# Choice of the tiles repeated through the tensor engine, and the slots of the layer-0 sum and accumulate work

A Trainium2 kernel in raw Bass, reviewed for correctness before it was run.

## The reference

~~~python
import numpy as np
import jax
import jax.numpy as jnp
def _softmax(x, axis=-1):
    return jax.nn.softmax(x, axis=axis)
def _gelu(x):
    return jax.nn.gelu(x, approximate=True)
def _silu(x):
    return jax.nn.silu(x)
def _sigmoid(x):
    return jax.nn.sigmoid(x)
def _layernorm(x, axis=-1, eps=1e-05):
    m = jnp.mean(x, axis=axis, keepdims=True)
    v = jnp.var(x, axis=axis, keepdims=True)
    return (x - m) / jnp.sqrt(v + eps)
def _scatter_add(tgt, idx, src, axis=0):
    return tgt.at[idx].add(src)
def _segment_sum(src, seg, n):
    return jax.ops.segment_sum(src, seg, n)
kernel_name = 'mk_dlrm_tower_d1_rec_r8_18cb6b'
def setup_inputs(seed: int=0):
    np.random.seed(seed)
    _w = jnp.asarray
    def _rec_inputs():
        import jax
        import jax.numpy as jnp
        _tk = jax.random.key(seed)
        dense_ctx = jax.random.normal(jax.random.fold_in(_tk, 190), (2048, 16), jnp.float32)
        ids = jnp.stack([jax.random.randint(jax.random.fold_in(_tk, 200 + f), (2048,), 0, v, jnp.int32) for f, v in enumerate([125000, 12500, 1000, 1000, 12500, 1250, 125000, 12500, 1000, 1250, 1250, 1000, 1250, 1250, 1250, 125000, 1000, 125000, 1250, 12500, 12500, 1000, 1000, 12500, 125000, 12500, 1250, 1250, 1000, 125000, 1000, 12500])], axis=1)
        tbl_0 = 0.05 * jax.random.normal(jax.random.fold_in(_tk, 500 + 0), (125000, 16), jnp.float32)
        tbl_1 = 0.05 * jax.random.normal(jax.random.fold_in(_tk, 500 + 1), (12500, 16), jnp.float32)
        tbl_2 = 0.05 * jax.random.normal(jax.random.fold_in(_tk, 500 + 2), (1000, 16), jnp.float32)
        tbl_3 = 0.05 * jax.random.normal(jax.random.fold_in(_tk, 500 + 3), (1000, 16), jnp.float32)
        tbl_4 = 0.05 * jax.random.normal(jax.random.fold_in(_tk, 500 + 4), (12500, 16), jnp.float32)
        tbl_5 = 0.05 * jax.random.normal(jax.random.fold_in(_tk, 500 + 5), (1250, 16), jnp.float32)
        tbl_6 = 0.05 * jax.random.normal(jax.random.fold_in(_tk, 500 + 6), (125000, 16), jnp.float32)
        tbl_7 = 0.05 * jax.random.normal(jax.random.fold_in(_tk, 500 + 7), (12500, 16), jnp.float32)
        tbl_8 = 0.05 * jax.random.normal(jax.random.fold_in(_tk, 500 + 8), (1000, 16), jnp.float32)
        tbl_9 = 0.05 * jax.random.normal(jax.random.fold_in(_tk, 500 + 9), (1250, 16), jnp.float32)
        tbl_10 = 0.05 * jax.random.normal(jax.random.fold_in(_tk, 500 + 10), (1250, 16), jnp.float32)
        tbl_11 = 0.05 * jax.random.normal(jax.random.fold_in(_tk, 500 + 11), (1000, 16), jnp.float32)
        tbl_12 = 0.05 * jax.random.normal(jax.random.fold_in(_tk, 500 + 12), (1250, 16), jnp.float32)
        tbl_13 = 0.05 * jax.random.normal(jax.random.fold_in(_tk, 500 + 13), (1250, 16), jnp.float32)
        tbl_14 = 0.05 * jax.random.normal(jax.random.fold_in(_tk, 500 + 14), (1250, 16), jnp.float32)
        tbl_15 = 0.05 * jax.random.normal(jax.random.fold_in(_tk, 500 + 15), (125000, 16), jnp.float32)
        tbl_16 = 0.05 * jax.random.normal(jax.random.fold_in(_tk, 500 + 16), (1000, 16), jnp.float32)
        tbl_17 = 0.05 * jax.random.normal(jax.random.fold_in(_tk, 500 + 17), (125000, 16), jnp.float32)
        tbl_18 = 0.05 * jax.random.normal(jax.random.fold_in(_tk, 500 + 18), (1250, 16), jnp.float32)
        tbl_19 = 0.05 * jax.random.normal(jax.random.fold_in(_tk, 500 + 19), (12500, 16), jnp.float32)
        tbl_20 = 0.05 * jax.random.normal(jax.random.fold_in(_tk, 500 + 20), (12500, 16), jnp.float32)
        tbl_21 = 0.05 * jax.random.normal(jax.random.fold_in(_tk, 500 + 21), (1000, 16), jnp.float32)
        tbl_22 = 0.05 * jax.random.normal(jax.random.fold_in(_tk, 500 + 22), (1000, 16), jnp.float32)
        tbl_23 = 0.05 * jax.random.normal(jax.random.fold_in(_tk, 500 + 23), (12500, 16), jnp.float32)
        tbl_24 = 0.05 * jax.random.normal(jax.random.fold_in(_tk, 500 + 24), (125000, 16), jnp.float32)
        tbl_25 = 0.05 * jax.random.normal(jax.random.fold_in(_tk, 500 + 25), (12500, 16), jnp.float32)
        tbl_26 = 0.05 * jax.random.normal(jax.random.fold_in(_tk, 500 + 26), (1250, 16), jnp.float32)
        tbl_27 = 0.05 * jax.random.normal(jax.random.fold_in(_tk, 500 + 27), (1250, 16), jnp.float32)
        tbl_28 = 0.05 * jax.random.normal(jax.random.fold_in(_tk, 500 + 28), (1000, 16), jnp.float32)
        tbl_29 = 0.05 * jax.random.normal(jax.random.fold_in(_tk, 500 + 29), (125000, 16), jnp.float32)
        tbl_30 = 0.05 * jax.random.normal(jax.random.fold_in(_tk, 500 + 30), (1000, 16), jnp.float32)
        tbl_31 = 0.05 * jax.random.normal(jax.random.fold_in(_tk, 500 + 31), (12500, 16), jnp.float32)
        _rk = jax.random.fold_in(_tk, 7)
        W_top1 = 0.0693375 * jax.random.normal(jax.random.fold_in(_tk, 801), (208, 512), jnp.float32)
        W_top2 = 0.0441942 * jax.random.normal(jax.random.fold_in(_tk, 802), (512, 256), jnp.float32)
        W_top3 = 0.0625 * jax.random.normal(jax.random.fold_in(_tk, 803), (256, 1), jnp.float32)
        b_top1 = jnp.zeros((512,), jnp.float32)
        b_top2 = jnp.zeros((256,), jnp.float32)
        return (dense_ctx, ids, tbl_0, tbl_1, tbl_2, tbl_3, tbl_4, tbl_5, tbl_6, tbl_7, tbl_8, tbl_9, tbl_10, tbl_11, tbl_12, tbl_13, tbl_14, tbl_15, tbl_16, tbl_17, tbl_18, tbl_19, tbl_20, tbl_21, tbl_22, tbl_23, tbl_24, tbl_25, tbl_26, tbl_27, tbl_28, tbl_29, tbl_30, tbl_31, W_top1, b_top1, W_top2, b_top2, W_top3)
    dense_ctx, ids, tbl_0, tbl_1, tbl_2, tbl_3, tbl_4, tbl_5, tbl_6, tbl_7, tbl_8, tbl_9, tbl_10, tbl_11, tbl_12, tbl_13, tbl_14, tbl_15, tbl_16, tbl_17, tbl_18, tbl_19, tbl_20, tbl_21, tbl_22, tbl_23, tbl_24, tbl_25, tbl_26, tbl_27, tbl_28, tbl_29, tbl_30, tbl_31, W_top1, b_top1, W_top2, b_top2, W_top3 = _rec_inputs()
    def _L0_rec_setup():
        import jax, jax.numpy as jnp
        import numpy as np
        B, M, D = (2048, 32, 16)
        LAYERS = [64, 64, 64]
        key = jax.random.key(seed)
        ks = jax.random.split(key, 4)
        inp = {'embeddings': jax.random.normal(ks[0], (B, M, D), dtype=jnp.float32)}
        hk_1 = M
        for i, hk in enumerate(LAYERS):
            scale = (2.0 / (M * hk_1 + hk)) ** 0.5
            inp[f'W{i}'] = jax.random.normal(ks[i + 1], (M, hk_1, hk), dtype=jnp.float32) * scale
            hk_1 = hk
        return inp
    _L0_rec_all = _L0_rec_setup()
    _L0_rec_in = {k: v for k, v in _L0_rec_all.items() if k in ('W0', 'W1', 'W2')}
    del _L0_rec_all
    return {'dense_ctx': dense_ctx, 'ids': ids, 'tbl_0': tbl_0, 'tbl_1': tbl_1, 'tbl_2': tbl_2, 'tbl_3': tbl_3, 'tbl_4': tbl_4, 'tbl_5': tbl_5, 'tbl_6': tbl_6, 'tbl_7': tbl_7, 'tbl_8': tbl_8, 'tbl_9': tbl_9, 'tbl_10': tbl_10, 'tbl_11': tbl_11, 'tbl_12': tbl_12, 'tbl_13': tbl_13, 'tbl_14': tbl_14, 'tbl_15': tbl_15, 'tbl_16': tbl_16, 'tbl_17': tbl_17, 'tbl_18': tbl_18, 'tbl_19': tbl_19, 'tbl_20': tbl_20, 'tbl_21': tbl_21, 'tbl_22': tbl_22, 'tbl_23': tbl_23, 'tbl_24': tbl_24, 'tbl_25': tbl_25, 'tbl_26': tbl_26, 'tbl_27': tbl_27, 'tbl_28': tbl_28, 'tbl_29': tbl_29, 'tbl_30': tbl_30, 'tbl_31': tbl_31, 'W_top1': W_top1, 'b_top1': b_top1, 'W_top2': W_top2, 'b_top2': b_top2, 'W_top3': W_top3, 'L0_rec_W0': _L0_rec_in['W0'], 'L0_rec_W1': _L0_rec_in['W1'], 'L0_rec_W2': _L0_rec_in['W2']}
def reference(dense_ctx, ids, tbl_0, tbl_1, tbl_2, tbl_3, tbl_4, tbl_5, tbl_6, tbl_7, tbl_8, tbl_9, tbl_10, tbl_11, tbl_12, tbl_13, tbl_14, tbl_15, tbl_16, tbl_17, tbl_18, tbl_19, tbl_20, tbl_21, tbl_22, tbl_23, tbl_24, tbl_25, tbl_26, tbl_27, tbl_28, tbl_29, tbl_30, tbl_31, W_top1, b_top1, W_top2, b_top2, W_top3, L0_rec_W0, L0_rec_W1, L0_rec_W2):
    import jax
    import jax.numpy as jnp
    def _L0_rec_ref(embeddings, W0, W1, W2):
        import jax, jax.numpy as jnp
        import numpy as np
        B, M, D = (2048, 32, 16)
        LAYERS = [64, 64, 64]
        x0 = embeddings
        xk = x0
        outs = []
        for W in (W0, W1, W2):
            xk = jax.nn.relu(jnp.einsum('bmd,bhd,mhk->bkd', x0, xk, W))
            outs.append(jnp.sum(xk, axis=2))
        return jnp.concatenate(outs, axis=1)
    e = jnp.stack([tbl_0[ids[:, 0]], tbl_1[ids[:, 1]], tbl_2[ids[:, 2]], tbl_3[ids[:, 3]], tbl_4[ids[:, 4]], tbl_5[ids[:, 5]], tbl_6[ids[:, 6]], tbl_7[ids[:, 7]], tbl_8[ids[:, 8]], tbl_9[ids[:, 9]], tbl_10[ids[:, 10]], tbl_11[ids[:, 11]], tbl_12[ids[:, 12]], tbl_13[ids[:, 13]], tbl_14[ids[:, 14]], tbl_15[ids[:, 15]], tbl_16[ids[:, 16]], tbl_17[ids[:, 17]], tbl_18[ids[:, 18]], tbl_19[ids[:, 19]], tbl_20[ids[:, 20]], tbl_21[ids[:, 21]], tbl_22[ids[:, 22]], tbl_23[ids[:, 23]], tbl_24[ids[:, 24]], tbl_25[ids[:, 25]], tbl_26[ids[:, 26]], tbl_27[ids[:, 27]], tbl_28[ids[:, 28]], tbl_29[ids[:, 29]], tbl_30[ids[:, 30]], tbl_31[ids[:, 31]]], axis=1)
    z = _L0_rec_ref(e, L0_rec_W0, L0_rec_W1, L0_rec_W2)
    z = z.reshape(z.shape[0], -1)
    h = jnp.concatenate([z, dense_ctx], axis=1)
    h = jnp.maximum(h @ W_top1 + b_top1, 0.0)
    h = jnp.maximum(h @ W_top2 + b_top2, 0.0)
    y = h @ W_top3
    return y
_drawn_inputs = setup_inputs
def setup_inputs(seed=0):
    import zlib
    import numpy as np
    out = dict(_drawn_inputs(seed))
    spreads = {'b_top1': (0.0, 2.0), 'b_top2': (0.0, 0.8)}
    factors = {'tbl_0': 8.0,
     'tbl_1': 8.0,
     'tbl_2': 8.0,
     'tbl_3': 8.0,
     'tbl_4': 8.0,
     'tbl_5': 8.0,
     'tbl_6': 8.0,
     'tbl_7': 8.0,
     'tbl_8': 8.0,
     'tbl_9': 8.0,
     'tbl_10': 8.0,
     'tbl_11': 8.0,
     'tbl_12': 8.0,
     'tbl_13': 8.0,
     'tbl_14': 8.0,
     'tbl_15': 8.0,
     'tbl_16': 8.0,
     'tbl_17': 8.0,
     'tbl_18': 8.0,
     'tbl_19': 8.0,
     'tbl_20': 8.0,
     'tbl_21': 8.0,
     'tbl_22': 8.0,
     'tbl_23': 8.0,
     'tbl_24': 8.0,
     'tbl_25': 8.0,
     'tbl_26': 8.0,
     'tbl_27': 8.0,
     'tbl_28': 8.0,
     'tbl_29': 8.0,
     'tbl_30': 8.0,
     'tbl_31': 8.0,
     'L0_rec_W0': 3.395,
     'L0_rec_W1': 8.0,
     'L0_rec_W2': 8.0,
     'dense_ctx': 7.29}
    for name, (base, spread) in spreads.items():
        noise = np.random.default_rng([zlib.crc32(name.encode()), seed]).standard_normal(out[name].shape)
        drawn = base * np.exp(spread * noise) if base else spread * noise
        out[name] = jnp.asarray(drawn.astype(out[name].dtype))
    for name, factor in factors.items():
        out[name] = (out[name] * factor).astype(out[name].dtype)
    return out
~~~

## The kernel before

This version passed the check below.

~~~python
from contextlib import ExitStack
import concourse.bass as bass
import numpy as np
from concourse import mybir
FP32 = mybir.dt.float32
F32R = mybir.dt.float32r
I32 = mybir.dt.int32
U32 = mybir.dt.uint32
ACT = mybir.ActivationFunctionType
ALU = mybir.AluOpType
B, M, D, K = 2048, 32, 16, 64
NB = 128
BT = B // NB
BLK = 512
PAIRS = B * D // (2 * BLK)
H1, H2 = 512, 256
ND = 16
SHIFT_TILES = 5
NT = M * K // 128
DOUBLE = 8
SINGLE = NT - DOUBLE
PRODS = 4
BEHIND, AHEAD = 3, 4
REPEATED = list(range(6, NT, 3))
COPIED = [t for t in range(NT) if t not in REPEATED]
MLP = 3
STEP0, UNROLL, LOOPS = 3, 4, 6
FOLD = 128 * (SHIFT_TILES - 1) + M
LAST = PAIRS
LEAD = 4
SEQUENCE = {1: list(range(NT)), 2: list(range(DOUBLE, NT)) + list(range(DOUBLE))}
ORDER = ([(1, t) for t in SEQUENCE[1][:LEAD]]
         + [x for a, b in zip(SEQUENCE[2][:NT - LEAD], SEQUENCE[1][LEAD:]) for x in ((2, a), (1, b))]
         + [(2, t) for t in SEQUENCE[2][NT - LEAD:]])
SLOTS = len(ORDER)
ROWS_SLOT = {p - AHEAD: p for p, (layer, t) in enumerate(ORDER) if layer == 1 and t in REPEATED}
PREP_SLOT = 1
SQ_SLOT = {5: 0, 8: 1, 11: 2, 17: 3, 23: 4}
L0_SLOT = {8: 0, 12: 1, 16: 2, 21: 3, 26: 4}
SPLIT_HIGH_SLOT, SPLIT_LOW_SLOT = 22, 25
DENSE_SLOT = 20
MLP1_SLOT = {28: (0, 1, 2, 3)}
MLP2_SLOT, MLP3_SLOT = 31, 5
X3_SLOT, X1_SLOT, X2_SLOT = 3, 27, 31
USES = len(REPEATED) + SHIFT_TILES + 1
USES_BEFORE = SHIFT_TILES + 1
def is_int(x):
    return isinstance(x, int)
def within(x, low, high):
    return not is_int(x) or low <= x <= high
class Step:
    def __init__(self, c, k):
        self.c, self.k = c, k
        self.s = UNROLL * c + (STEP0 + k)
        self.b = 2 * c + (STEP0 + k) // 2
        self.odd = (STEP0 + k) % 2
        evens = self.b + self.odd
        if is_int(self.s):
            self.event = 1 + 2 * max(self.b - 1, 0) + max(evens - 2, 0)
        else:
            self.event = 1 + 2 * (self.b - 1) + (evens - 2)
        self.use = USES * self.s + USES_BEFORE
        self.use_parity = (USES * (STEP0 + k) + USES_BEFORE) % 2
    def uses(self, slot):
        n = 0
        for t in range(slot + 1):
            found = []
            if t in ROWS_SLOT and self.unit(ROWS_SLOT[t]):
                found.append(("rows", self.unit(ROWS_SLOT[t])))
            if t in SQ_SLOT and within(self.s, 0, PAIRS - 2):
                found.append(("sums", SQ_SLOT[t]))
            if t == PREP_SLOT and within(self.s, 0, PAIRS - 2):
                found.append(("prep", None))
            n += len(found)
        n -= len(found)
        return [(kind, what, self.use + n + i, (self.use_parity + n + i) % 2)
                for i, (kind, what) in enumerate(found)]
    def use_of(self, kind, slot):
        return [index for k, _, index, _ in self.uses(slot) if k == kind][0]
    def of_parity(self, d):
        return self.c + ((STEP0 + self.k) // 2 + d) // 2 + 1
    def pair_parity(self, d):
        return (STEP0 + self.k + d) % 2
    def tile_parity(self, d=0):
        return ((STEP0 + self.k + d) // 2) % 2
    def at(self, d):
        if is_int(self.s):
            return peeled(self.s + d) if 0 <= self.s + d <= LAST else None
        return Step(self.c, self.k + d)
    def has(self, layer):
        return within(self.s, 0, PAIRS - 1) if layer == 1 else within(self.s, 1, LAST)
    def unit(self, pos):
        d, pos = pos // SLOTS, pos % SLOTS
        step = self.at(d) if d else self
        return Unit(step, pos) if step and step.has(ORDER[pos][0]) else None
class Unit:
    def __init__(self, step, pos):
        self.step, self.pos = step, pos
        self.layer, self.tile = ORDER[pos]
        d = 0 if self.layer == 1 else -1
        self.pair, self.pp = step.s + d, step.pair_parity(d)
        self.first = self.tile == SEQUENCE[self.layer][0]
        self.last = self.tile == SEQUENCE[self.layer][-1]
        s = step.s
        before = sum(step.has(layer) for layer, _ in ORDER[:pos])
        self.index = (0 if is_int(s) and s == 0 else 2 * NT * s - NT) + before
        self.buf = before % PRODS
        self.place = self.tile - DOUBLE if self.tile >= DOUBLE else SINGLE + DOUBLE * self.pp + self.tile
def peeled(s):
    return Step((s - STEP0) // UNROLL, (s - STEP0) % UNROLL)
def run_steps(eng, one_step):
    for s in range(STEP0):
        one_step(None, peeled(s))
    with eng.Fori(0, LOOPS) as c:
        for k in range(UNROLL):
            one_step(c, Step(c, k))
    for s in range(STEP0 + UNROLL * LOOPS, LAST + 1):
        one_step(None, peeled(s))
def tower(nc, dense, ids, tables, w_top1, b_top1, w_top2, b_top2, w_top3, w0, w1, w2,
          sel_rows, sel_sums, sel_fold, identity, x0_rows, out):
    with ExitStack() as ctx:
        def sb(name, shape, dt=FP32):
            return ctx.enter_context(nc.sbuf_tensor(name, shape, dt))
        def pb(name, shape):
            return ctx.enter_context(nc.psum_tensor(name, shape, FP32))
        def sem(name):
            return ctx.enter_context(nc.semaphore(name))
        ident = sb("ident", [128, 128])
        ident_r = sb("ident_r", [128, 128], F32R)
        rows = sb("rows", [2 * M, len(REPEATED), 128], F32R)
        sums = sb("sums", [2 * M, SHIFT_TILES, 128], F32R)
        u = sb("u", [128, SHIFT_TILES, K])
        wk = {1: sb("w1s", [128, NT, K]), 2: sb("w2s", [128, NT, K])}
        wt_a = sb("wt_a", [128, H1])
        wt_b = sb("wt_b", [K + ND + 1, H1])
        wt2 = sb("wt2", [128, H1 // 128, H2])
        wt3 = sb("wt3", [128, H2 // 128])
        bt2 = sb("bt2", [128, H2 // 128])
        idx = [sb(f"idx{i}", [128, M], I32) for i in range(2)]
        emb = sb("emb", [128, M, D])
        parts = sb("parts", [128, D, 2, M], F32R)
        x0 = [sb(f"x0_{i}", [2 * M, 2, BLK], F32R) for i in range(2)]
        sq = [sb(f"sq{i}", [128, 2, BLK]) for i in range(2)]
        xk = {l: [sb(f"x{l}_{i}", [128, 2, BLK]) for i in range(2)] for l in (1, 2)}
        x3 = [sb(f"x3_{i}", [128, BLK]) for i in range(2)]
        fields = sb("fields", [M, 2, BLK])
        prod = sb("prod", [128, PRODS, 2, BLK])
        kept = sb("kept", [128, SINGLE + 2 * DOUBLE, 2, BLK])
        mixed = sb("mixed", [128, B])
        dense_t = mixed[64:64 + ND + 1, :]
        y = mixed[96:97, :]
        z2 = sb("z2", [128, 2, BLK])
        z = {1: [mixed[0:64, i * BLK:(i + 1) * BLK] for i in range(2)], 2: [z2[:, i, :] for i in range(2)]}
        zh23 = sb("zh23", [128, 2, 2 * NB])
        zh = {1: mixed[0:64, 2 * BLK:2 * BLK + 2 * NB], 2: zh23[:, 0, :], 3: zh23[:, 1, :]}
        zr12, zr3, z3b = sb("zr12", [128, NB]), sb("zr3", [128, NB]), sb("z3b", [K, NB])
        z3_dense = sb("z3_dense", [K + ND + 1, NB])
        h1 = sb("h1", [128, H1 // 128, NB])
        h2 = sb("h2", [128, H2 // 128, NB])
        def stage(place, p, shape):
            n = int(np.prod(shape))
            flat = kept[0:p, place:place + -(-n // (2 * BLK)), :, :].rearrange("p s h n -> p (s h n)")[:, 0:n]
            return flat.rearrange("p (a b) -> p a b", b=shape[1])
        rows_raw = stage(0, 2 * M, (len(REPEATED), 128))
        sums_raw = stage(1, 2 * M, (SHIFT_TILES, 128))
        w0_in = stage(2, 128, (M * M // 128, K))
        dense_in = stage(3, 128, (BT, ND + 1))
        fold = stage(4, 128, (M * M // 128, FOLD))
        wide = pb("wide", [128, 2, 2, BLK])
        acc = [pb(f"acc{l}", [128, BLK]) for l in range(3)]
        exch = pb("exch", [128, BLK])
        WTOP_DMAS = 6
        s_ids = [sem(f"ids_loaded{i}") for i in range(2)]
        s_const = sem("consts_loaded")
        s_w0 = sem("w0_loaded")
        s_w12 = sem("w12_loaded")
        s_wtop = sem("wtop_loaded")
        s_gather = sem("gathered")
        s_go = sem("gather_may_start")
        s_sel = sem("selectors_ready")
        s_ones = sem("ones_ready")
        s_dtr = sem("dense_transposed")
        s_dt = sem("dense_t_ready")
        s_high = sem("high_ready")
        s_low = sem("low_ready")
        s_ev = sem("event_ready")
        s_taken = sem("event_taken")
        s_l0 = sem("l0_tile_done")
        s_wide = sem("wide_ready")
        s_took = sem("wide_taken")
        s_copied = {t: sem(f"rows_copied{t}") for t in COPIED}
        s_stored = sem("fields_stored")
        s_carry = sem("fields_seen")
        s_prod = sem("prod_ready")
        s_unit = sem("unit_done")
        s_x = {1: sem("x1_ready"), 2: sem("x2_ready"), 3: sem("x3_ready")}
        s_half_a = {1: sem("z1_half_a_added"), 2: sem("z2_half_a_added")}
        s_z = {1: sem("z1_summed"), 2: sem("z2_summed"), 3: sem("z3_summed")}
        s_half = sem("z_halved")
        s_zr = sem("z_reduced")
        s_z3b = sem("z3_moved")
        s_z3 = sem("z3_joined")
        s_dense = sem("dense_picked")
        s_y = sem("y_ready")
        s_out = sem("out_stored")
        block = ctx.enter_context(nc.Block())
        @block.sync
        def _(sp):
            def load_ids(b, par):
                sp.dma_start(idx[par][:, :], ids[bass.ds(b * NB, NB), :]).then_inc(s_ids[par], 16)
            load_ids(0, 0)
            load_ids(1, 1)
            sp.dma_start(dense_in[:, :, 0:ND], dense.rearrange("(t p) f -> p t f", p=NB)).then_inc(s_const, 16)
            sp.dma_start(ident[:, :], identity).then_inc(s_const, 16)
            sp.dma_start(sums_raw[:, :, :], sel_sums).then_inc(s_const, 16)
            sp.dma_start(rows_raw[:, :, :], sel_rows).then_inc(s_const, 16)
            for l, w in ((1, w1), (2, w2)):
                for mi in range(2):
                    sp.dma_start(wk[l][64 * mi:64 * mi + 64, :, :],
                                 w.rearrange("(i two) h k -> two h i k", two=2)[mi]).then_inc(s_w12, 16)
            sp.dma_start(wt_a[:, :], w_top1[0:2 * K, :]).then_inc(s_wtop, 16)
            sp.dma_start(wt_b[0:K + ND, :], w_top1[2 * K:3 * K + ND, :]).then_inc(s_wtop, 16)
            sp.dma_start(wt_b[K + ND:K + ND + 1, :], b_top1.rearrange("(a n) -> a n", a=1)).then_inc(s_wtop, 16)
            sp.dma_start(wt2[:, :, :], w_top2.rearrange("(k p) n -> p k n", p=128)).then_inc(s_wtop, 16)
            sp.dma_start(wt3[:, :], w_top3.rearrange("(k p) n -> p (k n)", p=128),
                         allow_slow_non_contiguous=True).then_inc(s_wtop, 16)
            sp.dma_start(bt2[:, :], b_top2.rearrange("(k p) -> p k", p=128),
                         allow_slow_non_contiguous=True).then_inc(s_wtop, 16)
            def copy_rows(pair, pp, reader, t):
                if reader:
                    sp.wait_ge(s_prod, reader.index + 1)
                place = t - DOUBLE if t >= DOUBLE else SINGLE + DOUBLE * pp + t
                for r in range(2):
                    sp.dma_start(kept[64 * r:64 * r + 64, place, :, :],
                                 x0_rows[pp, 2 * t + r:2 * t + r + 1, :, :].to_broadcast([64, 2, BLK]))\
                        .then_inc(s_copied[t], 16)
            def store_fields(pair, pp, index):
                sp.wait_ge(s_took, index + 1)
                sp.dma_start(x0_rows[pp], fields[:, :, :]).then_inc(s_stored, 16)
            def await_fields(pair):
                sp.wait_ge(s_stored, 16 * (pair + 1))
                sp.sem_inc(s_carry, 1)
            store_fields(0, 0, 1)
            await_fields(0)
            for t in COPIED:
                if t < DOUBLE:
                    copy_rows(0, 0, None, t)
            def one_step(c, st):
                s, b = st.s, st.b
                if not st.odd:
                    if within(b, 2, BT):
                        sp.wait_ge(s_y, b - 1)
                        store(b - 2)
                    if within(b, 0, BT - 3):
                        sp.wait_ge(s_gather, 16 * M * (b + 1))
                        load_ids(b + 2, st.tile_parity())
                for t in COPIED:
                    if t >= DOUBLE and within(s, 0, PAIRS - 1):
                        copy_rows(s, st.pair_parity(0), st.unit(ORDER.index((2, t))), t)
                    if t == DOUBLE and within(s, 0, PAIRS - 2):
                        store_fields(s + 1, st.pair_parity(1), st.use_of("sums", min(SQ_SLOT)))
                if within(s, 0, PAIRS - 2):
                    await_fields(s + 1)
                    for t in COPIED:
                        if t < DOUBLE:
                            copy_rows(s + 1, st.pair_parity(1), st.unit(ORDER.index((2, t))), t)
            def store(b):
                sp.dma_start(out.rearrange("b one -> one b")[:, bass.ds(b * NB, NB)], y[:, bass.ds(b * NB, NB)])\
                    .then_inc(s_out, 16)
            run_steps(sp, one_step)
            sp.wait_ge(s_y, BT)
            store(BT - 1)
            sp.wait_ge(s_out, 16 * BT)
        @block.gpsimd
        def _(pool):
            def gather(b, par, nth, lo, hi):
                if lo == 0:
                    pool.wait_ge(s_ids[par], 16 * nth)
                    if not is_int(b) or b > 0:
                        pool.wait_ge(s_low, b)
                        pool.wait_ge(s_high, b)
                pool.sem_inc(s_go, 1)
                for m in range(lo, hi):
                    pool.indirect_dma_start(
                        emb[:, m, :], None, tables[m],
                        bass.IndirectOffsetOnAxis(ap=idx[par][:, m:m + 1].bitcast(U32), axis=0)
                    ).then_inc(s_gather, 16)
            def z_of_layer(l, pair, pp, tp, b):
                p = 64 * l
                a_half, b_half = xk[l][pp][0:p, 0, :], xk[l][pp][0:p, 1, :]
                pool.wait_ge(s_x[l], pair + 1)
                if pp == 0:
                    if not is_int(b) or b >= 2:
                        pool.wait_ge(s_half, 3 * (b - 1))
                    pool.tensor_tensor(z[l][tp], a_half, b_half, ALU.add).then_inc(s_z[l], 1)
                else:
                    pool.wait_ge(s_z[l], pair)
                    pool.tensor_tensor(z[l][tp], z[l][tp], a_half, ALU.add).then_inc(s_half_a[l], 1)
                    pool.wait_ge(s_half_a[l], b + 1)
                    pool.tensor_tensor(z[l][tp], z[l][tp], b_half, ALU.add).then_inc(s_z[l], 1)
            def z_reduce(b, tp):
                pool.wait_ge(s_z[1], 2 * b + 2)
                pool.wait_ge(s_z[2], 2 * b + 2)
                for l in (1, 2):
                    pool.tensor_tensor(zh[l], z[l][tp][:, 0:2 * NB], z[l][tp][:, 2 * NB:4 * NB], ALU.add)\
                        .then_inc(s_half, 1)
                pool.wait_ge(s_half, 3 * b + 2)
                pool.tensor_tensor(zr12[:, :], zh[2][:, 0:NB], zh[2][:, NB:2 * NB], ALU.add).then_inc(s_zr, 1)
                pool.wait_ge(s_zr, 3 * b + 1)
                pool.tensor_tensor(zr12[0:64, :], zh[1][:, 0:NB], zh[1][:, NB:2 * NB], ALU.add).then_inc(s_zr, 1)
                pool.wait_ge(s_x[3], 2 * b + 2)
                pool.tensor_tensor(x3[0][:, :], x3[0][:, :], x3[1][:, :], ALU.add).then_inc(s_z[3], 1)
                pool.wait_ge(s_z[3], b + 1)
                pool.tensor_tensor(zh[3], x3[0][:, 0:2 * NB], x3[0][:, 2 * NB:4 * NB], ALU.add).then_inc(s_half, 1)
                pool.wait_ge(s_half, 3 * b + 3)
                pool.tensor_tensor(zr3[:, :], zh[3][:, 0:NB], zh[3][:, NB:2 * NB], ALU.add).then_inc(s_zr, 1)
                pool.wait_ge(s_zr, 3 * b + 3)
            def join_z3(b):
                pool.wait_ge(s_z3b, b + 1)
                pool.tensor_tensor(z3_dense[0:K, :], zr3[0:K, :], z3b[:, :], ALU.add).then_inc(s_z3, 1)
            pool.memset(dense_in[:, :, ND:ND + 1], 1.0).then_inc(s_ones, 1)
            gather(0, 0, 1, 0, M)
            gather(1, 1, 1, 0, M // 2)
            z_of_layer(1, 0, 0, 0, 0)
            def one_step(c, st):
                s, b = st.s, st.b
                if st.odd:
                    if within(b, 1, BT):
                        z_reduce(b - 1, st.tile_parity(-2))
                    if within(b, 0, BT - 3):
                        gather(b + 2, st.tile_parity(), st.of_parity(2), 0, M // 2)
                    if within(b, 1, BT):
                        join_z3(b - 1)
                else:
                    if within(b, 0, BT - 2):
                        gather(b + 1, st.tile_parity(2), None, M // 2, M)
                    if within(b, 2, BT):
                        pool.wait_ge(s_y, b - 1)
                if within(s, 0, PAIRS - 2):
                    z_of_layer(1, s + 1, st.pair_parity(1), st.tile_parity(1), b + st.odd)
                if within(s, 0, PAIRS - 1):
                    z_of_layer(2, s, st.pair_parity(0), st.tile_parity(), b)
            run_steps(pool, one_step)
            pool.wait_ge(s_y, BT - 1)
            z_reduce(BT - 1, (BT - 1) % 2)
            join_z3(BT - 1)
        @block.scalar
        def _(act):
            act.dma_start(w0_in[:, :, :], w0.rearrange("m h k -> (m h) k").rearrange("(a p) k -> p a k", p=128))\
                .then_inc(s_w0, 16)
            act.dma_start(fold[:, :, :], sel_fold).then_inc(s_w0, 16)
            def split_high(b):
                act.wait_ge(s_gather, 16 * M * (b + 1))
                nc.scalar.copy(parts[:, :, 0, :], emb[:, :, :].rearrange("p m d -> p d m")).then_inc(s_high, 1)
            def take_x0(index, buf, pp):
                act.wait_ge(s_wide, index + 1)
                nc.scalar.copy(x0[pp][:, :, :], wide[0:2 * M, buf, :, :]).then_inc(s_took, 1)
            def square(index, buf, t, pair):
                p = 128 if t < SHIFT_TILES - 1 else M
                if t >= 2:
                    act.wait_ge(s_l0, SHIFT_TILES * pair + t - 1)
                elif not is_int(pair) or pair > 0:
                    act.wait_ge(s_l0, SHIFT_TILES * pair - t)
                act.wait_ge(s_wide, index + 1)
                if t == 0:
                    if not is_int(pair) or pair > 0:
                        act.wait_ge(s_stored, 16 * pair)
                    nc.scalar.copy(fields[:, :, :], wide[0:M, buf, :, :])
                nc.scalar.activation(sq[t % 2][0:p, :, :], wide[0:p, buf, :, :], ACT.Square).then_inc(s_took, 1)
            def evacuate(layer, st, d):
                nxt, pair, pp = layer + 1, st.s + d, st.pair_parity(d)
                if layer == 0:
                    act.wait_ge(s_l0, SHIFT_TILES * (pair + 1))
                else:
                    last = (st if layer == 1 else st.at(-1)).unit(ORDER.index((layer, SEQUENCE[layer][-1])))
                    act.wait_ge(s_unit, last.index + 1)
                if nxt == 3:
                    if pp == 0 and not (is_int(pair) and pair < 2):
                        act.wait_ge(s_half, 3 * (st.b - 1))
                    nc.scalar.activation(x3[pp][:, :], acc[2][:, :], ACT.Relu).then_inc(s_x[3], 1)
                    return
                if not is_int(pair) or pair >= 2:
                    user = st.at(-1).unit(ORDER.index((nxt, SEQUENCE[nxt][-1])))
                    act.wait_ge(s_prod, user.index + 1)
                    act.wait_ge(s_z[nxt], pair - 1)
                for half in range(2):
                    for copy in range(2):
                        last = nc.scalar.activation(xk[nxt][pp][64 * copy:64 * copy + 64, half, :],
                                                    acc[layer][64 * half:64 * half + 64, :], ACT.Relu)
                last.then_inc(s_x[nxt], 1)
            def keep_rows(index, buf, q):
                step = q.step if q.tile >= DOUBLE else q.step.at(-1)
                reader = step and step.unit(ORDER.index((2, q.tile)))
                if reader:
                    act.wait_ge(s_prod, reader.index + 1)
                act.wait_ge(s_wide, index + 1)
                nc.scalar.copy(kept[:, q.place, :, :], wide[:, buf, :, :]).then_inc(s_took, 1)
            def mlp_inputs(b):
                nc.scalar.copy(z3_dense[K:K + ND + 1, :], dense_t[:, bass.ds(b * NB, NB)]).then_inc(s_dense, 1)
                act.wait_ge(s_zr, 3 * b + 3)
                nc.scalar.copy(z3b[:, :], zr3[K:2 * K, :]).then_inc(s_z3b, 1)
            def mlp_event(e, n, b):
                act.wait_ge(s_ev, e + 1)
                if n == 0:
                    nc.scalar.activation(h1[:, :, :], exch[:, :].rearrange("p (m b) -> p m b", b=NB),
                                         ACT.Relu).then_inc(s_taken, 1)
                elif n == 1:
                    for j in range(H2 // 128):
                        last = nc.scalar.activation(h2[:, j, :], exch[:, j * NB:(j + 1) * NB], ACT.Relu,
                                                    bias=bt2[:, j:j + 1])
                    last.then_inc(s_taken, 1)
                else:
                    nc.scalar.copy(y[:, bass.ds(b * NB, NB)], exch[0:1, 0:NB]).then_inc(s_taken, 1)
                    act.wait_ge(s_taken, e + 1)
                    act.sem_inc(s_y, 1)
            split_high(0)
            act.wait_ge(s_ev, 1)
            nc.scalar.copy(u[:, 0:SHIFT_TILES - 1, :],
                           exch[:, 0:(SHIFT_TILES - 1) * K].rearrange("p (t k) -> p t k", k=K))
            nc.scalar.copy(u[0:M, SHIFT_TILES - 1, :],
                           exch[0:M, (SHIFT_TILES - 1) * K:SHIFT_TILES * K]).then_inc(s_taken, 1)
            take_x0(0, 0, 0)
            for t in range(SHIFT_TILES):
                square(1 + t, (1 + t) % 2, t, 0)
            evacuate(0, peeled(0), 0)
            act.wait_ge(s_wtop, 16 * WTOP_DMAS)
            def one_step(c, st):
                s, b, e = st.s, st.b, st.event
                for slot in range(SLOTS):
                    for kind, what, index, buf in st.uses(slot):
                        if kind == "rows":
                            keep_rows(index, buf, what)
                        elif kind == "sums":
                            square(index, buf, what, s + 1)
                        else:
                            take_x0(index, buf, st.pair_parity(1))
                    if slot == SPLIT_HIGH_SLOT and not st.odd and within(b, 0, BT - 2):
                        split_high(b + 1)
                    if st.odd and within(b, 1, BT):
                        if slot == DENSE_SLOT:
                            mlp_inputs(b - 1)
                        if slot in (max(MLP1_SLOT), MLP2_SLOT):
                            mlp_event(e, int(slot == MLP2_SLOT), b - 1)
                            e = e + 1
                    if not st.odd and slot == MLP3_SLOT and within(b, 2, BT):
                        mlp_event(e, 2, b - 2)
                        e = e + 1
                    if slot == X3_SLOT and within(s, 2, LAST):
                        evacuate(2, st, -2)
                    if slot == X1_SLOT and within(s, 0, PAIRS - 2):
                        evacuate(0, st, 1)
                    if slot == X2_SLOT and within(s, 0, PAIRS - 1):
                        evacuate(1, st, 0)
            run_steps(act, one_step)
            act.wait_ge(s_unit, 2 * NT * PAIRS)
            nc.scalar.activation(x3[1][:, :], acc[2][:, :], ACT.Relu).then_inc(s_x[3], 1)
            mlp_inputs(BT - 1)
            e = peeled(LAST).event + 1
            for n in range(MLP):
                mlp_event(e + n, n, BT - 1)
        @block.vector
        def _(dve):
            dve.wait_ge(s_const, 16 * 4)
            nc.vector.tensor_copy(sums[:, :, :], sums_raw[:, :, :]).then_inc(s_sel, 1)
            nc.vector.tensor_copy(rows[:, :, :], rows_raw[:, :, :]).then_inc(s_sel, 1)
            nc.vector.tensor_copy(ident_r[:, :], ident[:, :]).then_inc(s_sel, 1)
            dve.wait_ge(s_dtr, 1)
            nc.vector.tensor_copy(dense_t, wide[0:ND + 1, :, :, :].rearrange("p a b c -> p (a b c)"))\
                .then_inc(s_dt, 1)
            def split_low(b):
                dve.wait_ge(s_high, b + 1)
                nc.vector.tensor_tensor(parts[:, :, 1, :], emb[:, :, :].rearrange("p m d -> p d m"),
                                        parts[:, :, 0, :].bitcast(FP32), ALU.subtract).then_inc(s_low, 1)
            split_low(0)
            def products(q):
                if q.first:
                    dve.wait_ge(s_x[q.layer], q.pair + 1)
                if q.layer == 1 and q.tile in COPIED:
                    dve.wait_ge(s_copied[q.tile], 32 * (q.pair + 1))
                elif q.layer == 1:
                    dve.wait_ge(s_took, q.step.use_of("rows", q.pos - AHEAD) + 1)
                if not is_int(q.index) or q.index >= PRODS:
                    dve.wait_ge(s_unit, q.index - PRODS + 1)
                nc.vector.tensor_tensor(prod[:, q.buf, :, :], kept[:, q.place, :, :],
                                        xk[q.layer][q.pp][:, :, :], ALU.mult).then_inc(s_prod, 1)
            def one_step(c, st):
                for slot in range(SLOTS):
                    if slot == SPLIT_LOW_SLOT and not st.odd and within(st.b, 0, BT - 2):
                        split_low(st.b + 1)
                    q = st.unit(slot)
                    if q:
                        products(q)
            run_steps(dve, one_step)
        @block.tensor
        def _(pe):
            mm = nc.tensor.matmul
            def exchange(e):
                pe.wait_ge(s_taken, e)
            def buffer(index):
                if not is_int(index) or index >= 2:
                    pe.wait_ge(s_took, index - 1)
            def transpose(index, buf, pp, b):
                buffer(index)
                if pp == 0:
                    pe.wait_ge(s_low, b + 1)
                for i in range(D // 2):
                    last = mm(wide[0:2 * M, buf, i // 4, i % 4 * NB:(i % 4 + 1) * NB],
                              parts[:, D // 2 * pp + i, :, :].rearrange("p a m -> p (a m)"), ident_r[:, :],
                              start=True, stop=True)
                last.then_inc(s_wide, 1)
            def sum_fields(index, buf, t, pp):
                buffer(index)
                for half in range(2):
                    last = mm(wide[:, buf, half, :], sums[:, t, :], x0[pp][:, half, :],
                              start=True, stop=True)
                last.then_inc(s_wide, 1)
            def l0_tile(index, t, pair):
                p = 128 if t < SHIFT_TILES - 1 else M
                pe.wait_ge(s_took, index + 1)
                if t == 0 and not (is_int(pair) and pair == 0):
                    pe.wait_ge(s_x[1], pair)
                for half in range(2):
                    last = mm(acc[0][64 * half:64 * half + 64, :], u[0:p, t, :], sq[t % 2][0:p, half, :],
                              start=t == 0, stop=t == SHIFT_TILES - 1)
                last.then_inc(s_l0, 1)
            def repeat_rows(index, buf, q):
                buffer(index)
                for half in range(2):
                    last = mm(wide[:, buf, half, :], rows[:, REPEATED.index(q.tile), :],
                              x0[q.pp][:, half, :], start=True, stop=True)
                last.then_inc(s_wide, 1)
            def contract(q):
                pe.wait_ge(s_prod, q.index + 1)
                if q.first and not (is_int(q.pair) and q.pair == 0):
                    pe.wait_ge(s_x[q.layer + 1], q.pair)
                for half in range(2):
                    last = mm(acc[q.layer][64 * half:64 * half + 64, :], wk[q.layer][:, q.tile, :],
                              prod[:, q.buf, half, :], start=q.first, stop=q.last)
                last.then_inc(s_unit, 1)
            def mlp1(e, chunks, b):
                if 0 in chunks:
                    exchange(e)
                    pe.wait_ge(s_zr, 3 * (b + 1))
                    pe.wait_ge(s_z3, b + 1)
                    pe.wait_ge(s_dense, b + 1)
                for m in chunks:
                    c = slice(m * 128, (m + 1) * 128)
                    mm(exch[:, c], wt_a[:, c], zr12[:, :], start=True, stop=False)
                    last = mm(exch[:, c], wt_b[:, c], z3_dense[:, :], start=False, stop=True)
                if H1 // 128 - 1 in chunks:
                    last.then_inc(s_ev, 1)
            def mlp2(e):
                exchange(e)
                for j in range(H2 // 128):
                    for k in range(H1 // 128):
                        last = mm(exch[:, j * NB:(j + 1) * NB], wt2[:, k, j * 128:(j + 1) * 128], h1[:, k, :],
                                  start=k == 0, stop=k == H1 // 128 - 1)
                last.then_inc(s_ev, 1)
            def mlp3(e):
                exchange(e)
                for k in range(H2 // 128):
                    last = mm(exch[0:1, 0:NB], wt3[:, k:k + 1], h2[:, k, :], start=k == 0, stop=k == H2 // 128 - 1)
                last.then_inc(s_ev, 1)
            pe.wait_ge(s_const, 16 * 4)
            pe.wait_ge(s_ones, 1)
            for b in range(BT):
                last = nc.tensor.transpose(wide[0:ND + 1, b // 8, b // 4 % 2, (b % 4) * NB:(b % 4 + 1) * NB],
                                           dense_in[:, b, :], ident[:, :])
            last.then_inc(s_dtr, 1)
            pe.wait_ge(s_w0, 16 * 2)
            for t in range(SHIFT_TILES):
                p = 128 if t < SHIFT_TILES - 1 else M
                for a in range(M * M // 128):
                    last = mm(exch[0:p, t * K:(t + 1) * K], fold[:, a, t * 128:t * 128 + p], w0_in[:, a, :],
                              start=a == 0, stop=a == M * M // 128 - 1)
            last.then_inc(s_ev, 1)
            pe.wait_ge(s_sel, 3)
            pe.wait_ge(s_dt, 1)
            transpose(0, 0, 0, 0)
            pe.wait_ge(s_took, 1)
            pe.wait_ge(s_taken, 1)
            for t in range(SHIFT_TILES):
                sum_fields(1 + t, (1 + t) % 2, t, 0)
                if t:
                    l0_tile(t, t - 1, 0)
            l0_tile(SHIFT_TILES, SHIFT_TILES - 1, 0)
            pe.wait_ge(s_w12, 16 * 4)
            pe.wait_ge(s_wtop, 16 * WTOP_DMAS)
            def one_step(c, st):
                s, b, e = st.s, st.b, st.event
                for slot in range(SLOTS):
                    behind = st.unit(slot - BEHIND)
                    if behind:
                        contract(behind)
                    if slot in L0_SLOT and within(s, 0, PAIRS - 2):
                        t = L0_SLOT[slot]
                        l0_tile(st.use_of("sums", [x for x in SQ_SLOT if SQ_SLOT[x] == t][0]), t, s + 1)
                    if slot == min(SQ_SLOT) and within(s, 0, PAIRS - 2):
                        pe.wait_ge(s_took, st.use_of("prep", PREP_SLOT) + 1)
                    for kind, what, index, buf in st.uses(slot):
                        if kind == "rows":
                            repeat_rows(index, buf, what)
                        elif kind == "prep":
                            transpose(index, buf, st.pair_parity(1), b + st.odd)
                        else:
                            sum_fields(index, buf, what, st.pair_parity(1))
                    if st.odd and within(b, 1, BT):
                        if slot in MLP1_SLOT:
                            mlp1(e, MLP1_SLOT[slot], b - 1)
                            if slot == max(MLP1_SLOT):
                                e = e + 1
                        if slot == MLP2_SLOT:
                            mlp2(e)
                            e = e + 1
                    if not st.odd and slot == MLP3_SLOT and within(b, 2, BT):
                        mlp3(e)
                        e = e + 1
            run_steps(pe, one_step)
            for i in range(BEHIND):
                contract(peeled(LAST).unit(SLOTS - BEHIND + i))
            e = peeled(LAST).event + 1
            for chunks in MLP1_SLOT.values():
                mlp1(e, chunks, BT - 1)
            mlp2(e + 1)
            mlp3(e + 2)
def kernel(**inputs):
    import numpy as _np
    import concourse.bacc as _bacc
    from concourse import mybir as _mybir
    from concourse.bass_utils import run_bass_kernel_spmd as _run
    nc = _bacc.Bacc("TRN2", target_bir_lowering=False, num_devices=1)
    arrays = {}
    def dram(name, a):
        a = _np.ascontiguousarray(a)
        arrays[f"in_{name}"] = a
        return nc.dram_tensor(f"in_{name}", a.shape, _mybir.dt.from_np(a.dtype), kind="ExternalInput").ap()
    args = {n: dram(n, inputs[n]) for n in inputs}
    p = _np.arange(2 * M)[:, None, None]
    tile = _np.array(REPEATED)[None, :, None]
    q = _np.arange(128)[None, None, :]
    sel_rows = (p % M == 2 * tile + q // 64).astype(_np.float32)
    t = _np.arange(SHIFT_TILES)[None, :, None]
    shift = 4 * t + q // M
    sel_sums = ((p % M == q % M) | (p % M == (q % M + shift) % M)).astype(_np.float32)
    m, h = _np.arange(M)[:, None, None], _np.arange(M)[None, :, None]
    col = _np.arange(FOLD)[None, None, :]
    shift, a = col // M, col % M
    z = (a + shift) % M
    pair = ((m == a) & (h == z)) | ((m == z) & (h == a) & (shift < M // 2))
    own = 1.0 * ((m == a) & (h == a)) - 0.5 * ((m == a) ^ (h == a))
    sel_fold = _np.where(shift == 0, own, 0.5 * pair).astype(_np.float32)
    sel_fold = sel_fold.reshape(M * M // 128, 128, FOLD).transpose(1, 0, 2)
    x0_rows = nc.dram_tensor("x0_rows", (2, M, 2, BLK), FP32, kind="Internal").ap()
    out = nc.dram_tensor("out_0", (B, 1), FP32, kind="ExternalOutput").ap()
    tower(nc, args["dense_ctx"], args["ids"], [args[f"tbl_{f}"] for f in range(M)],
          args["W_top1"], args["b_top1"], args["W_top2"], args["b_top2"], args["W_top3"],
          args["L0_rec_W0"], args["L0_rec_W1"], args["L0_rec_W2"],
          dram("sel_rows", sel_rows), dram("sel_sums", sel_sums), dram("sel_fold", sel_fold),
          dram("identity", _np.eye(128, dtype=_np.float32)), x0_rows, out)
    r = _run(nc, [arrays], core_ids=[0])
    return r.results[0]["out_0"]
~~~

## The change

The change picks a new set of layer tiles, 6, 8, 11 and 14, whose `x0` rows are repeated by a selector matmul; the other twelve tiles still receive their rows by broadcast DMA from `x0_rows`. It also moves the layer-0 slots in `SQ_SLOT` and `L0_SLOT`, so that field sums, squares and accumulating matmuls fall in line with the new repeat slots. The number of repeated tiles stays at four, so the count of `wide` uses per step is unchanged and only the timing along the 32 slots moves.

~~~diff
--- before.py
+++ after.py
@@ -20,9 +20,9 @@
 DOUBLE = 8
 SINGLE = NT - DOUBLE
 PRODS = 4
 BEHIND, AHEAD = 3, 4
-REPEATED = list(range(6, NT, 3))
+REPEATED = [6, 8, 11, 14]
 COPIED = [t for t in range(NT) if t not in REPEATED]
 MLP = 3
 STEP0, UNROLL, LOOPS = 3, 4, 6
 FOLD = 128 * (SHIFT_TILES - 1) + M
@@ -34,10 +34,10 @@
          + [(2, t) for t in SEQUENCE[2][NT - LEAD:]])
 SLOTS = len(ORDER)
 ROWS_SLOT = {p - AHEAD: p for p, (layer, t) in enumerate(ORDER) if layer == 1 and t in REPEATED}
 PREP_SLOT = 1
-SQ_SLOT = {5: 0, 8: 1, 11: 2, 17: 3, 23: 4}
-L0_SLOT = {8: 0, 12: 1, 16: 2, 21: 3, 26: 4}
+SQ_SLOT = {5: 0, 9: 1, 15: 2, 18: 3, 21: 4}
+L0_SLOT = {9: 0, 13: 1, 18: 2, 22: 3, 26: 4}
 SPLIT_HIGH_SLOT, SPLIT_LOW_SLOT = 22, 25
 DENSE_SLOT = 20
 MLP1_SLOT = {28: (0, 1, 2, 3)}
 MLP2_SLOT, MLP3_SLOT = 31, 5
~~~

## The check

The check is the build for the chip, then a run in the instruction-level simulator with its race detector on. The run must end, and the outputs must be finite and agree with the reference within bounds. The ways it can end:

A. it passes
B. a data race: two accesses to the same memory (SBUF, PSUM or DRAM) that nothing orders, a PSUM bank conflict among them
C. a semaphore race: a wait that different increments can meet, or an increment or clear that is not ordered with a wait and can change what the wait sees
D. deadlock or hang: instructions wait on each other for ever, whether the build finds the cycle, the simulator stops, or the run times out
E. NaN or inf turns up in an output or on the way
F. wrong values: finite, but they differ from the reference by more than the check allows
G. a read of memory that was never written or still holds another tile's data, or an access out of bounds
H. the build refuses the kernel: no space, an operand or instruction that the hardware rules do not allow, or a check of the builder such as low-precision accumulation
I. the chip stops the program with an error

## The review, before the run

**Derived tables.** Layer-1 tile t (t ≥ 4) sits at position 2t−3, so tiles 6, 8, 11 and 14 are at 9, 13, 19 and 25. `ROWS_SLOT` keys become 5, 9, 15 and 21. `COPIED` becomes 0–5, 7, 9, 10, 12, 13, 15. Tile 8 leaves `COPIED`; before the change it was in it.

**`wide` uses, safe.** `USES` is still 10. The order in a step is prep (0), rows6 (1), sums0 (2), rows8 (3), sums1 (4), rows11 (5), sums2 (6), sums3 (7), rows14 (8), sums4 (9). PE and ACT both walk `st.uses(slot)`, so index and parity agree. `buffer` waits for `s_took >= index - 1`, which covers the use two back.

**`sq` and `acc[0]`, safe.** `square` for t = 2, 3, 4 at slots 15, 18, 21 needs l0 tiles 0, 1, 2, which PE issues at slots 9, 13, 18. Each `L0_SLOT` lies after its `SQ_SLOT`. Tile 0 waits on `s_x[1]`, and slot 26 precedes `X1_SLOT` 27.

**`kept`, safe.** `keep_rows` for tiles 8, 11 and 14 runs at slots 9, 15 and 21. It waits on `s_prod` for the layer-2 readers at positions 4, 10 and 16, which DVE issues earlier. Places 0, 3 and 6 held `rows_raw`, `dense_in` and part of `fold`. Those were read before PE passed `s_sel`, `s_dt` and `s_taken`, so the ACT writes are ordered through `s_wide`.

**`fields` and `x0_rows`, the least trusted place.** In SP's `one_step`, the store of the next pair's fields hangs on a loop over `COPIED`:

`for t in COPIED:` … `if t == DOUBLE and within(s, 0, PAIRS - 2): store_fields(s + 1, ...)`

`DOUBLE` is 8. With 8 in `REPEATED`, the loop visits 0–5, 7, 9, 10, 12, 13, 15 and the condition is never true. No `store_fields` is emitted in any step, peeled or looped. The only store left is `store_fields(0, 0, 1)` before the steps.

Counts on `s_stored`:
- Increments: one DMA, total 16. The Trainium skill's DMA page says a transfer has landed at its full 16, and no other instruction adds to this semaphore.
- Step 0 then runs `await_fields(1)`, which is `sp.wait_ge(s_stored, 16 * (pair + 1))` = 32. It can never be met.

Consequences, trip by trip:
- Step 0 computes normally. The pair-0 copies for t < 8 were issued before the steps, and those for 9, 10, 12, 13, 15 come before the blocked wait. Each `s_copied[t]` in use reaches 32.
- ACT's `square` for pair 1 needs `s_stored >= 16` and passes, so `fields` is rewritten safely after the first store.
- SP stops at the wait for 32, so no pair-1 copy is issued.
- DVE in step 1, position 0 (layer 1, tile 0, pair 1) waits for `s_copied[0] >= 64` and stops.
- PE stops at slot 3 of step 1, in `contract` on `s_prod`.
- ACT stops at slot 5, waiting for `s_wide` from PE's repeat of tile 6.
- Pool stops on `s_x`, and nothing can release SP.

If SP did get past, ACT's `square` for pair 2 would also wait for `s_stored >= 32`.

**Could another failure come first?** Step 0 has its reads and writes ordered as above. Every tile DVE multiplies in step 0 has been loaded or repeated. No stale `x0_rows` is read, because SP blocks before the first pair-1 copy. Shapes, dtypes, SBUF and PSUM sizes are unchanged, so the build has no new reason to refuse an instruction. Numerics are unchanged, since `sel_rows` is built from `REPEATED`.

The old list [6, 9, 12, 15] kept 8 in `COPIED`, which is why the same SP code worked before.

Chances: A 2%, B 1%, C 1%, D 94%, E 0.5%, F 0.5%, G 0.5%, H 0.5%, I 0%.

Forecast: D.

## The result

The version deadlocked.

~~~text
DeadlockException: Deadlock detected!
simulate(): machine quiescent with 7 timeline(s) still parked — deadlock:
  core 0 I-1653: parked on SemWait { wait: SyncWait { sync_type: semaphore, id: 117, ant_name: Some("wide_ready"), wait_mode: sem_ge_imm, wait_value: Some(18), wait_reg: None }, receive_overhead_ns: 8 }
  core 0 I-1656: parked on DeviceAcquire { device: Engine { engine: Activation, component: WAIT_STAGE }, role: OTHER, parts: DeviceParts { mask: 65535, mode: 0 } }
  core 0 I-2589: parked on SemWait { wait: SyncWait { sync_type: semaphore, id: 119, ant_name: Some("rows_copied0"), wait_mode: sem_ge_imm, wait_value: Some(64), wait_reg: None }, receive_overhead_ns: 11 }
  core 0 I-4070: parked on SemWait { wait: SyncWait { sync_type: semaphore, id: 133, ant_name: Some("prod_ready"), wait_mode: sem_ge_imm, wait_value: Some(17), wait_reg: None }, receive_overhead_ns: 12 }
  core 0 I-973: parked on SemWait { wait: SyncWait { sync_type: semaphore, id: 135, ant_name: Some("x1_ready"), wait_mode: sem_ge_imm, wait_value: Some(3), wait_reg: None }, receive_overhead_ns: 35 }
  core 0 I-975: parked on DeviceAcquire { device: Engine { engine: Pool, component: WAIT_STAGE }, role: OTHER, parts: DeviceParts { mask: 65535, mode: 0 } }
  core 0 I-99: parked on SemWait { wait: SyncWait { sync_type: semaphore, id: 131, ant_name: Some("fields_stored"), wait_mode: sem_ge_imm, wait_value: Some(32), wait_reg: None }, receive_overhead_ns: 0 }
  The program has branches, so an instruction said to be still to come may never run.
  Core 0: SP is stuck at I-99 (EventSemaphore, just before kernel.py:234): fields_stored (Sem131) is 16 and must be >= 32. Everything found on this core that adds to it has run; SP I-69 (DMACopy, kernel.py:239) is the last in program order.
  Core 0: PE is stuck at I-4070 (EventSemaphore, just before kernel.py:537): prod_ready (Sem133) is 16 and must be >= 17. DVE I-2590 (TensorTensor, kernel.py:484) would add 1, but comes 1 instruction after I-2589, where DVE is stuck; 367 more instructions would add to it.
  Core 0: ACT is stuck at I-1653 (TensorCopy, kernel.py:397): wide_ready (Sem117) is 17 and must be >= 18. PE I-4082 (Matmult, kernel.py:529) would add 1, but comes 9 instructions after I-4070, where PE is stuck; 102 more instructions would add to it.
  Core 0: PL is stuck at I-973 (TensorTensor, kernel.py:295): x1_ready (Sem135) is 2 and must be >= 3. ACT I-1686 (Activation, kernel.py:388) would add 1, but comes 22 instructions after I-1653, where ACT is stuck; 9 more instructions would add to it.
[cut]
~~~

## Why

**The fault.** The change makes `REPEATED = [6, 8, 11, 14]`, so `COPIED` loses tile 8. The only per-step store of the next pair's fields sits inside SP's loop `for t in COPIED:` behind `if t == DOUBLE and within(s, 0, PAIRS - 2):`, and `DOUBLE` is 8. With 8 gone from the list the condition is never true, so no step emits `store_fields`. The old list [6, 9, 12, 15] left 8 in `COPIED`, so the same SP code worked before.

**The missing increment.** In SP's order, `store_fields(0, 0, 1)` stands first and adds 16. The per-step store would come next, in step 0's copy loop. `await_fields(s + 1)` stands after that loop and in step 0 runs `sp.wait_ge(s_stored, 16 * (pair + 1))` with pair 1, which is 32. The tool reports `fields_stored (Sem131) is 16 and must be >= 32`, and `Everything found on this core that adds to it has run`. This is a wait whose increment does not exist, not a cycle at its root.

**The other engines.** Each of the following waits for something placed after a stuck instruction.
- DVE: `rows_copied0` must reach 64 = 32 · (1 + 1), for layer 1, tile 0, pair 1. Its adder, `copy_rows(s + 1, ...)`, stands after SP's blocked wait.
- PE: `prod_ready` is 16, the sixteen layer-1 units of step 0. Step 1's first unit has index 2·16·1 − 16 = 16 and needs 17. That product, I-2590, comes after DVE's I-2589.
- ACT: step 1's uses start at 10·1 + 6 = 16. The transpose of `PREP_SLOT` has run (17 reached); the repeat of tile 6, index 17, needs 18. PE I-4082 comes after I-4070.
- Pool: `z_of_layer(1, s + 1, ...)` in step 1 is pair 2 and needs `x1_ready` 3. ACT I-1686 comes after I-1653.

The two `WAIT_STAGE` entries belong to ACT and Pool, which are already stuck.

**Lines not involved.** The new `SQ_SLOT` and `L0_SLOT` tables do not cause this. `x1_ready` stands at 2, so layer 0 of pair 1 was finished in step 0 under the new slots. The choice of 6, 11 and 14 is not involved either; only 8 matters.

**Repair.** No repair is shown. A small one is to tie the store to the first copied tile of the upper group:

```
FIRST_UPPER = min(t for t in COPIED if t >= DOUBLE)
...
if t == FIRST_UPPER and within(s, 0, PAIRS - 2):
```

Not run. Here that is tile 9. The store then follows `copy_rows` of tile 9, whose `s_prod` wait, from step 1 on, is on the layer-2 reader at position 6 of the same step (step 0 has no such reader, and nothing old in that half to protect). That lies past the previous step's last layer-1 product, so the old readers of that half of `x0_rows` are still finished before it is overwritten. It restores the missing increment, so it would cure the fault and not silence the check.

**Not settled.** The run ended with SP in step 0 and the other engines in step 1. Whether the new slots hold over the later peeled steps and the `Fori` loop, and whether the results agree with the reference, is not shown.

## On a chip

It would hang on a chip as well: SP would wait for 32 on a semaphore to which only one DMA ever adds 16. This rests on the code, and on the Trainium skill's "Debugging Trainium Hangs", which lists unsatisfiable semaphore waits among the causes of a kernel that hangs.

## The review in hindsight

The review was right in cause, letter and sequence. The deciding step was to expand the derived list and hold it against a condition in unchanged code: "the loop visits 0–5, 7, 9, 10, 12, 13, 15 and the condition is never true". It then counted increments against waits, "one DMA, total 16" against 32, and the tool printed exactly those two numbers.

The trip-by-trip list of stalled engines also held. The tool confirms DVE at 64 on `rows_copied0`, PE in `contract` on `prod_ready`, ACT at the repeat of tile 6, and Pool on `x1_ready`.

The review checked the new slot tables before turning to SP and found them sound. The run shows that step 0 went through under them and no more: values were not compared, and what the review says of the slots in later steps is not shown. No real flaw shows.

## What to carry to other kernels

When a change edits a list, search unchanged code for conditions that compare a loop variable over that list with a fixed value. An instruction emitted under such a condition can disappear without any build error if the value leaves the list. After the edit, count every increment of each semaphore over the emitted program against the largest value waited for. When a deadlock report names many stuck engines, start with the one for which everything that adds to its semaphore has already run.
